# A change to a kernel

A Trainium2 kernel in raw Bass. Each change is traced through the code before it is run; then its result is given, and at the end why.

## The inputs

The reference program's inputs, by name, type and shape:

~~~text
x: float32 [8, 256, 512]
ctx_2048: float32 [8, 256, 512]
L0_xattn_Wq: float32 [512, 512]
L0_xattn_Wk: float32 [128, 512]
L0_xattn_Wv: float32 [128, 512]
L0_xattn_Wfc: float32 [512, 512]
L0_xattn_bfc: float32 [512]
L0_ffn_gate_weight: float32 [8, 512]
L0_ffn_gate_w: float32 [8, 352, 512]
L0_ffn_up_w: float32 [8, 352, 512]
L0_ffn_down_w: float32 [8, 512, 352]
L0_ffn_sh_gate_w: float32 [704, 512]
L0_ffn_sh_up_w: float32 [704, 512]
L0_ffn_sh_down_w: float32 [512, 704]
~~~

## The kernel

This version passes the check below. Parts that the changes do not touch are left out, as marked.

~~~python
from contextlib import ExitStack
import concourse.bass as bass
from concourse import mybir
F32 = mybir.dt.float32
BF16 = mybir.dt.bfloat16
I32 = mybir.dt.int32
F16 = mybir.dt.float16
ALU = mybir.AluOpType
ACT = mybir.ActivationFunctionType
AX = mybir.AxisListType
P = 128
D = 512
KD = D // P
BATCH, SEQ = 8, 256
T = BATCH * SEQ
TILES = T // P
HEADS, GROUPS, HD = 32, 8, 16
HPG = HEADS // GROUPS
SCALE = HD ** -0.5
# ... lines 20 to 25 left out
CUTS = 2 * (NE + SH)
# ... lines 27 to 33 left out
BLOCKS, BT = 4, 512
TPB = BT // P
# ... lines 36 to 38 left out
STACK = len(PARTS_Q) * HD
ROWS = STACK + 2
SIDES, SIDE = 2, P // 2
MG, HH, UB = 2, 2, BT // SEQ
UG = MG * UB
UNITS = BLOCKS * KD
NM = 2 * SIDES * MG * HH * UB
# ... lines 46 to 51 left out
VW = 32
FREE = 16
HELD = 5
CUTS_P2 = CUTS - 2 * HELD
# ... lines 56 to 58 left out
def build(nc, x, ctxT, wqT, wkvT, wfcT, bfc, gwT, wgu, wdn, out):
# ... lines 60 to 74 left out
    with ExitStack() as ctx:
        def sb(name, shape, dt=F32):
            return ctx.enter_context(nc.sbuf_tensor("sb_" + name, shape, dt))
        def sem(name):
            return ctx.enter_context(nc.semaphore(name))
        psum = ctx.enter_context(nc.psum_tensor("psum", [P, 8 * 512], F32))
        bank = [psum[:, i * 512:(i + 1) * 512] for i in range(8)]
# ... lines 82 to 85 left out
        def words(at, n):
            return weights[:, at:at + n]
        weights16 = weights[:].bitcast(F16)
        def dn_raw(slot):
            return words(DN0 + slot * DN_W, DN_W)
        def dn_place(e, part):
            at = 2 * (DN0 + e * DN_W if e < NE else SHDN0 + (e - NE) * DN_W) + part * DN_W
            return weights16[:, at:at + DN_W]
        def cut_place(h):
            e = h // 2
            at = 2 * (GU0 + e * GU_W if e < NE else SHGU0 + (e - NE) * GU_W) + h % 2 * HALF
            return weights16[:, at:at + HALF], weights16[:, at + GU_W:at + GU_W + HALF]
        q_words, k_words, v_words, p_words = MG * HH * BT // 2, MG * BT // 2, TPB * GROUPS * VW, 2 * HPG * SEQ
        P3_0 = SHGU0 - (KD * D + 4 * D + D)
        at = 0
        q_st = [words(at + s * q_words, q_words).bitcast(F16).rearrange("p (g h t) -> p g h t", g=MG, h=HH) for s in range(4)]
        at += 4 * q_words
        probs = [words(at + s * p_words, p_words).rearrange("p (k n) -> p k n", k=2) for s in range(2)]
        at += 2 * p_words
        v_res = [words(at + n * v_words, v_words).rearrange("p (a g c) -> p a g c", a=TPB, g=GROUPS) for n in range(BLOCKS)]
        at += BLOCKS * v_words
        P1_0 = at
        assert at <= GU0 + HELD * GU_W
        at = DN0 + (NE - HELD) * DN_W
# ... lines 110 to 116 stand in the diff
        at += 2 * KD * BT
        cxT = [words(at + s * KD * BT, KD * BT).rearrange("p (k t) -> p k t", k=KD) for s in range(2)]
        at += 2 * KD * BT
        assert at <= SHGU0 + SH * (GU_W + DN_W)
        at = P1_0
        wq_sb = words(at, KD * D).rearrange("p (k n) -> p k n", k=KD)
        at += KD * D
        wkv_sb = words(at, KD * 2 * P).rearrange("p (k n) -> p k n", k=KD)
        at += KD * 2 * P
        wq_words = words(at, KD * D)
        wq16 = wq_words.bitcast(F16).rearrange("p (s k n) -> p s k n", s=2, k=KD)
        at += KD * D
        parts = [words(at + s * BT, BT).bitcast(F16).rearrange("p (s t) -> p s t", s=2) for s in range(3)]
        at += 3 * BT
        max_stage = [words(at + s * HALF, HALF) for s in range(4)]
        at += 4 * HALF
        assert at <= KV_0
        assert P1_0 + HALF <= GU0 + HELD * GU_W
        stage_p2 = [words(P1_0, HALF), words(P3_0 + KD * D, HALF)]
        stage_p3 = [words(KV_0 + s * HALF, HALF) for s in range(2)] + [words(DN0 + DN_W, HALF)]
        assert KV_0 + 2 * HALF <= P3_0
        at = P3_0
        wfc_sb = words(at, KD * D).rearrange("p (k n) -> p k n", k=KD)
        at += KD * D
        a_in = [words(at + s * D, D) for s in range(2)]
        at += 2 * D
        oT = [words(at + s * D, D).rearrange("p (k t) -> p k t", k=KD) for s in range(2)]
        at += 2 * D
        bfc_sb = words(at, D)
        at += D
        assert at == SHGU0
# ... lines 148 to 170 left out
        half_max = sb("half_max", [P, CUTS])
        w_max = sb("w_max", [P, NE + SH])
        w_max_all = sb("w_max_all", [NE + SH, 1])
        w_exp = sb("w_exp", [P, NE + SH], I32)
        w_scale_i = sb("w_scale_i", [P, NE + SH], I32)
        w_inv_i = sb("w_inv_i", [P, NE + SH], I32)
        w_scale, w_inv = w_scale_i[:].bitcast(F32), w_inv_i[:].bitcast(F32)
        inv_slot = sb("inv_slot", [P, SLOTS + 1, 2])
        inv_now = sb("inv_now", [P, 2, 2])
        stats = sb("stats", [P, TPB, 6])
        y_scale = stats[:, 0, 0:4]
        mv = sb("mv", [P, TPB, 2])
        var_e = sb("var_e", [P, TPB])
        std = sb("std", [P, TPB])
        rs_a = sb("rs_a", [P, TPB])
        rs_b = sb("rs_b", [P, TPB])
        rstd = sb("rstd", [P, TPB])
        attn_u = [row(i).rearrange("p (a n) -> p a n", a=TPB) for i in range(2)]
        o_raw = [rows[:, at:at + SEQ] for at in (2 * D, 2 * D + SEQ, 5 * D, 5 * D + SEQ)]
# ... lines 190 to 196 stand in the diff
        kq_scale, kq_inv, exp_scale = small(112, 5), small(120, 5), small(128, BLOCKS)
        kq_row = [small(136 + s * P, P)[0:1] for s in range(2)]
        mvs = [mv[:], small(400, 2 * TPB).rearrange("p (a c) -> p a c", c=2)]
        rstds, warm = [rstd[:], small(408, TPB)], small(416, TPB)
        wq_squares = small(420, 2)
        WQ = BLOCKS
        w_max_first = small(136 + P, P)[0:NE + SH]
        nm = [rows[0:NM, 4 * D + s * P:4 * D + (s + 1) * P].bitcast(F16)
              .rearrange("p (s t) -> p s t", s=2) for s in range(2)]
        MXT = 2 * P
        res_in, x2_sb, xn2_sb = [row(0), row(1)], [row(2), row(3)], [row(4), row(5)]
        lnT = [row(6), row(7)]
        xb_sb = lnT
        ln16 = [zero_row[:].bitcast(F16), ln16_sb[:].bitcast(F16)]
        w_max_rows = row(6)[0:NE + SH, 0:P]
        tok_in, xT, mid, late = [row(0), row(1)], [row(2), row(3)], [row(4), row(5)], [row(6), row(7)]
        slot_in = late
        first_xT = [a.bitcast(F16) for a in a_in[0:2]]
# ... lines 215 to 217 left out
        gather_1, gather_2, res_out = [[words((TILES * j + q) * D, D) for q in range(TILES)] for j in range(3)]
# ... lines 219 to 260 left out
        dn_high, dn_scaled, dn_cut = sem("dn_high"), sem("dn_scaled"), sem("dn_cut")
        h_raw, h_square, h_factor, h_rooted = sem("h_raw"), sem("h_square"), sem("h_factor"), sem("h_rooted")
        y_factor, h_high, h_cut = sem("y_factor"), sem("h_high"), sem("h_cut")
        hT_ld = [sem(f"hT_ld{s}") for s in range(2)]
        consts = sem("consts")
        step = sem("step")
        pstep = sem("pstep")
        x_ld = [sem(f"x_ld{s}") for s in range(3)]
        c_ld = [sem(f"c_ld{s}") for s in range(2)]
        c_first = [sem(f"c_first{k}") for k in range(KD)]
        var_done, std_done, ln_done = sem("var_done"), sem("std_done"), sem("ln_done")
        xT_ready, xT_free = sem("xT_ready"), sem("xT_free")
        kq_ready, v_ready, v_free = sem("kq_ready"), sem("v_ready"), sem("v_free")
        part1, rest_done = sem("part1"), sem("rest_done")
        xT_high, ln_scales, ln_pool = sem("xT_high"), sem("ln_scales"), sem("ln_pool")
        wq_square, wq_high, wq_low = sem("wq_square"), sem("wq_high"), sem("wq_low")
        kq_max_done, kq_t, kq_all_done, kq_row_done, kq_tt, kq_read, kq_scaled = (
            sem("kq_max_done"), sem("kq_t"), sem("kq_all_done"), sem("kq_row_done"), sem("kq_tt"), sem("kq_read"), sem("kq_scaled"))
        parts_st = [sem(f"parts_st{b}") for b in range(3)]
# ... lines 280 to 286 stand in the diff
        attn_done = sem("attn_done")
        attn_st = [sem(f"attn_st{s}") for s in range(2)]
        a_ld, A_SEEN = (kq_t, kq_all_done, kq_row_done, kq_tt), BLOCKS + 1
        r_ld = [sem(f"r_ld{s}") for s in range(2)]
        ota_ready, ota_evac, fc_ready, xb_done = sem("ota_ready"), sem("ota_evac"), sem("fc_ready"), sem("xb_done")
        xb_ld = [sem(f"xb_ld{s}") for s in range(2)]
        xb_st = [sem(f"xb_st{s}") for s in range(2)]
        x2_done, ln2_done = sem("x2_done"), sem("ln2_done")
        lnt_ready, lnt_evac, gate_ready, gate_evac = sem("lnt_ready"), sem("lnt_evac"), sem("gate_ready"), sem("gate_evac")
        x2_stored = [sem(f"x2_stored{s}") for s in range(2)]
        xn2_stored = [sem(f"xn2_stored{s}") for s in range(2)]
        lnt_stored = [sem(f"lnt_stored{s}") for s in range(2)]
        max_ld = [sem(f"max_ld{s}") for s in range(4)]
        half_max_done, w_max_done, w_max_t, w_max_b0, w_max_b, w_max_tt, scale_done = (
            sem("half_max_done"), sem("w_max_done"), sem("w_max_t"), sem("w_max_b0"), sem("w_max_b"), sem("w_max_tt"), sem("scale_done"))
        gu_ld = [sem(f"gu_ld{s}") for s in range(3)]
        gu_first, gu_scaled, gu_cut, gu_cut_v = sem("gu_first"), sem("gu_scaled"), sem("gu_cut"), sem("gu_cut_v")
        ln16_done, xt_first, x_cut_high = sem("ln16_done"), sem("xt_first"), sem("x_cut_high")
        soft_in, soft_exp, sel_done, pre_ready, slots_done, offs_done = (
            sem("soft_in"), sem("soft_exp"), sem("sel_done"), sem("pre_ready"), sem("slots_done"), sem("offs_done"))
        wq_ld, NM_SEEN = nm_in[0:2], (16, 16, 0, 0)
        wq_squared, SOFT_SEEN = soft_in, 2
        iotas, hot_ready, table_ready, toks_done = sem("iotas"), sem("hot_ready"), sem("table_ready"), sem("toks_done")
        dn_ld_last, FC_SEEN = w_fc, 48
        x2_ld, sx_ld, MAX_SEEN = max_ld[0:2], max_ld[2:4], 16 * CUTS // 4
        SX_SEEN = MAX_SEEN + 16 * EARLY // 2
        base_st = [sem(f"base_st{s}") for s in range(2)]
        g_ready, u_ready, sil_done = sem("g_ready"), sem("u_ready"), sem("sil_done")
        dn_done, y_evac = sem("dn_done"), sem("y_evac")
        slot_ld = [sem(f"slot_ld{s}") for s in range(2)]
        xt_ready, xt_evac = sem("xt_ready"), sem("xt_evac")
        y_st = [sem(f"y_st{s}") for s in range(2)]
        lx_ld, LX_SEEN = c_ld, (16, 32)
        cx2_ld, CX2_SEEN = c_first, 32
        gat_ld = [sem(f"gat_ld{q}") for q in range(4)]
        out_done = sem("out_done")
        out_st, OUT_SEEN = x_ld + [w_q], (32, 16, 16, 0)
        B0, C0 = PA, PA + PB
        GU_BANKS = [(0, 1), (2, 3)]
        Y_BANKS = [4, 5]
# ... lines 327 to 332 stand in the diff
            return 2 * m + 1 if m < 2 else 2 * m + 2
        def shared_inv(c):
            return w_inv[:, NE + c:NE + c + 1]
        block = ctx.enter_context(nc.Block())
        @block.sync
        def _(sp):
            def load_ctx(n):
                s = n % 2
                if n >= 2:
                    sp.wait_ge(v_ready, n - 1)
                if n == 0:
                    for k in range(KD):
                        sp.dma_start(wkv_sb[:, k, :], wkvT[:, k, :]).then_inc(c_first[k], 16)
                        sp.dma_start(cxT[s][:, k, :], ctxT[n, :, k, :]).then_inc(c_first[k], 16)
                else:
                    sp.dma_start(cxT[s], ctxT[n]).then_inc(c_ld[s], 16)
            def load_x_block(n):
                if n >= 3:
                    sp.wait_ge(xT_ready, TPB * (n - 2))
# ... lines 352 to 382 left out
            def load_unit(n, m):
                for side in range(SIDES):
                    for i in range(len(PARTS_Q)):
                        at = SIDE * side + HD * i
                        sp.dma_start(
                            q_st[m][at:at + HD].rearrange("d g h t -> d (g h t)"),
                            q_parts[PARTS_Q[i], m, bass.ds(n, 1)]
                            .rearrange("o (d a x) t -> (o a) d (x t)", d=HD, a=SIDES)[side]).then_inc(st_ld[m], 16)
                        sp.dma_start(
                            k_st[m][at:at + HD].rearrange("d g t -> d (g t)"),
                            k_parts[PARTS_K[i], bass.ds(n, 1)]
                            .rearrange("o (d a x) t -> (o a) d (x t)", d=HD, a=KD)[m]).then_inc(st_ld[m], 16)
            first_units = {(1, 2): 0, (2, 1): 1, (2, 3): 2, (3, 2): 3}
            for n in range(BLOCKS):
# ... lines 397 to 400 left out
                for l in range(KQ):
# ... lines 402 to 404 left out
                    if (n, l) in first_units:
                        if n == 1:
                            for b in range(3):
                                sp.wait_ge(parts_st[b], FREE + 16 * len(range(b, KQ, 3)))
                            sp.wait_ge(kones, 2 * 4)
                        load_unit(0, first_units[n, l])
            for b in range(3):
                sp.wait_ge(parts_st[b], FREE + 16 * len(range(b, BLOCKS * KQ, 3)))
            sp.wait_ge(kq_ready, KQ * BLOCKS)
            def nm_rows(v):
                sp.wait_ge(nm_done, v + 1)
# ... lines 416 to 418 left out
            def store_attn(u):
                sp.wait_ge(attn_done, UG * (u + 1))
                n, m = u // KD, u % KD
                sp.dma_start(attn_dram[n * TPB:(n + 1) * TPB, :, m * P:(m + 1) * P].rearrange("a p c -> p a c"),
                             attn_u[u % 2]).then_inc(attn_st[u % 2], 16)
# ... lines 424 to 427 left out
            for u in range(1, UNITS - 3):
                nm_rows(u + 1)
                sp.wait_ge(pv_ready, u * UG)
# ... lines 431 to 436 left out
            for u in range(12, 16):
                if u + 2 < UNITS:
                    nm_rows(u + 2)
                for i in {12: (0, 1, 2), 13: (3, 4), 14: (6, 7, 8)}.get(u, ()):
                    load_ring(i)
                if u == 15:
                    sp.wait_ge(attn_st[0], FREE + 16 * BATCH)
# ... lines 444 to 447 left out
                if u == 13:
                    for s in range(2):
                        sp.wait_ge(attn_st[s], FREE + 16 * 2)
                    sp.wait_ge(gu_cut, CUTS_P2)
# ... lines 452 to 459 left out
            sp.wait_ge(attn_st[1], FREE + 16 * BATCH)
# ... lines 461 to 491 left out
            for t in range(TILES - 2, TILES):
# ... lines 493 to 495 left out
                sp.wait_ge(lnt_stored[t % 2], FREE + 16)
# ... lines 497 to 508 left out
            for s in range(2):
                sp.wait_ge(lnt_stored[s], FREE + 16 * TILES // 2)
                sp.wait_ge(x2_stored[s], FREE + 16 * TILES // 2)
                sp.wait_ge(xn2_stored[s], FREE + 16 * TILES // 2)
# ... lines 513 to 616 left out
        def _(pool):
# ... lines 618 to 635 left out
            for n in range(BLOCKS):
                nc.gpsimd.memset(v_res[n], 0.0).then_inc(v_ones, 1)
                pool.wait_ge(v_ones, 2 * n + 1)
                nc.gpsimd.memset(v_res[n][:, :, :, HD:HD + 1], 1.0).then_inc(v_ones, 1)
# ... lines 640 to 648 left out
                    nc.gpsimd.tensor_scalar(x_in[n % 3][:, a, :], x_in[n % 3][:, a, :], mvs[n % 2][:, a, 0:1],
                                            rstds[n % 2][:, a:a + 1], ALU.subtract, ALU.mult).then_inc(ln_pool, 1)
            cut_order = list(range(2 * HELD, CUTS)) + list(range(2 * HELD))
            def load_cut(c):
                h = cut_order[c]
                nc.gpsimd.dma_start(stage_p2[c % 2], wgu[h // 2, :, h % 2 * HALF:(h % 2 + 1) * HALF]).then_inc(gu_ld[c % 2], 16)
            def load_held(h):
                nc.gpsimd.dma_start(stage_p3[h % 3], wgu[h // 2, :, h % 2 * HALF:(h % 2 + 1) * HALF]).then_inc(gu_ld[h % 3], 16)
            def scaled_weights(c):
                return stage_p2[c % 2] if c < CUTS_P2 else stage_p3[(c - CUTS_P2) % 3], w_scale[:, cut_order[c] // 2:cut_order[c] // 2 + 1]
            def scale_weights(c):
                stage, scale = scaled_weights(c)
                pool.wait_ge(gu_first, c + 1)
                nc.gpsimd.tensor_tensor(stage, stage, scale.broadcast_to([P, HALF]), ALU.mult).then_inc(gu_scaled, 1)
            def pool_cuts(c):
                return c + 1 if c < CUTS_P2 else CUTS_P2 + (c - CUTS_P2) // 2 + 1
            def second_part(c):
                stage, _ = scaled_weights(c)
                high, low = cut_place(cut_order[c])
# ... lines 668 to 682 stand in the diff
                pool.wait_ge(parts_st[b], FREE + 16 * len(range(b, BLOCKS * KQ, 3)))
            for c in range(2):
                load_cut(c)
            def load_x(t):
                if t >= 2:
                    pool.wait_ge(xb_st[t % 2], t // 2 * 16)
                nc.gpsimd.dma_start(xb_sb[t % 2], x_tiles[t]).then_inc(xb_ld[t % 2], 16)
            def add_bias(t):
                pool.wait_ge(xb_ld[t % 2], t // 2 * 16 + 16)
                nc.gpsimd.tensor_tensor(xb_sb[t % 2], xb_sb[t % 2], bfc_sb, ALU.add).then_inc(xb_done, 1)
                pool.wait_ge(xb_done, t + 1)
# ... lines 694 to 706 stand in the diff
                for j, raw in enumerate(pieces):
                    scaled = nc.gpsimd.tensor_tensor(raw, raw, dn_scale[:, e:e + 1].broadcast_to([P, n]), ALU.mult)
                scaled.then_inc(dn_scaled, 1)
                pool.wait_ge(dn_scaled, count)
                for j, raw in enumerate(pieces):
                    part = nc.gpsimd.tensor_tensor(dn_place(e, 1)[:, j * n:(j + 1) * n], raw,
                                                   dn_place(e, 0)[:, j * n:(j + 1) * n], ALU.subtract)
                part.then_inc(dn_cut, 1)
            pool.wait_ge(attn_done, UNITS * UG)
            pool.wait_ge(dn_max_done, NE + SH)
            for h in range(3):
                load_held(h)
            for c in range(CUTS_P2, CUTS):
                h = c - CUTS_P2
                if h % 2 == 0:
                    scale_weights(c)
                    second_part(c)
                else:
# ... lines 725 to 741 left out
            for s in range(2):
                pool.wait_ge(xn2_stored[s], FREE + 16 * TILES // 2)
            for m in range(SLOTS):
                gather_slot(m)
            for s in range(2):
                pool.wait_ge(y_st[s], FREE + 16 * ((SLOTS + 1 - s) // 2))
            for q in range(2 * EARLY):
# ... lines 749 to 751 left out
                elif q > 0:
# ... lines 753 to 758 left out
        def _(act):
            act.dma_start(x_in[0], x_blocks[0]).then_inc(x_ld[0], 16)
            for stored in parts_st + lnt_stored:
                act.sem_inc(stored, FREE)
            act.wait_ge(consts, 2)
            def cut_first(n, l):
# ... lines 765 to 768 left out
                act.wait_ge(parts_st[par], FREE + 16 * uses)
# ... lines 770 to 778 left out
            def neg_max_rows(v, s, par):
                act.wait_ge(nm_done, v + 1)
# ... lines 781 to 792 left out
            def v_out(n):
                act.wait_ge(v_ready, n + 1)
                act.wait_ge(v_ones, 2 * n + 2)
                nc.scalar.copy(v_res[n][:, :, :, 0:HD],
# ... lines 797 to 817 left out
                v_out(n)
                cut_first(n, 0)
                if n == BLOCKS - 1:
                    neg_max_rows(0, 0, 0)
                for i in range(SQUARES[n][0]):
                    square_half(h)
                    h += 1
                if n < 2:
                    std_block(1 + n)
                for l in range(1, KQ):
                    cut_first(n, l)
                    for i in range(SQUARES[n][l]):
                        square_half(h)
                        h += 1
                    if n == 1 and l == 2:
                        std_block(3)
                        nc.scalar.activation(warm, ident[:, 0:TPB], ACT.Exp)
            def attn_out(G):
                act.wait_ge(pv_ready, G + 1)
# ... lines 837 to 842 stand in the diff
                nc.scalar.reg_load(exp_by[n], exp_scale[0:1, n:n + 1].bitcast(I32))
            for G in range(UNITS * UG):
                n = G // (UG * KD)
                for f in range(FILLS):
                    kt, pair = f // 2, f % 2
                    act.wait_ge(st_ready, G * FILLS + (f + 1))
                    if f == 0 and G >= 2:
                        act.wait_ge(pv_ready, G - 1)
                    nc.scalar.activation(probs[G % 2][:, kt, pair * 512:(pair + 1) * 512], bank[4 + f % 2], ACT.Exp,
# ... lines 852 to 858 stand in the diff
            def lnt_out(t, s, stored):
                act.wait_ge(lnt_ready, t + 1)
                act.wait_ge(lnt_stored[s], stored * 16 + FREE)
                nc.scalar.activation(ln16[s][:, 0:D], bank[4 + s][:], ACT.Copy, scale=X_SCALE)
                nc.scalar.copy(lnT[s], bank[4 + s][:]).then_inc(lnt_evac, 1)
            def gate_out(t, s):
                act.wait_ge(gate_ready, t + 1)
                nc.scalar.copy(logits[:, bass.ds(t, 1), :], bank[6 + s][:, 0:NE].unsqueeze(1)).then_inc(gate_evac, 1)
            def std2(t):
                act.wait_ge(var_done, t + (BLOCKS + 1))
                nc.scalar.activation(std[:, 0:1], var_e[:, 0:1], ACT.Sqrt).then_inc(std_done, 1)
            for s in range(2):
                act.wait_ge(xb_st[s], 16 * TILES // 2)
            ot_evac(0, 0)
            for t in range(2):
                ot_evac(t + 1, (t + 1) % 2)
                std2(t)
            def dn_first(e, pieces):
                for j, raw in enumerate(pieces):
# ... lines 878 to 880 left out
            def first_part(h):
                act.wait_ge(gu_ld[h % 3], (16 * CUTS_P2 // 2 if h % 3 < 2 else 0) + h // 3 * 16 + 16)
                nc.scalar.activation(cut_place(h)[0], stage_p3[h % 3], ACT.Copy,
                                     scale=w_scale[:, h // 2:h // 2 + 1]).then_inc(gu_first, 1)
            for t in range(2, TILES):
# ... lines 886 to 891 left out
                if t - 2 < 2 * HELD:
                    first_part(t - 2)
# ... lines 894 to 940 left out
            assert TOTAL % 2 == 1 and B0 % 2 == 0 and C0 % 2 == 1
# ... lines 942 to 970 left out
            nc.scalar.copy(hT[0][:, 0, :, :], last_hT[0]).then_inc(h_high, 1)
        @block.tensor
        def _(pe):
# ... lines 974 to 988 left out
            def project_q(n, m, between=None):
# ... lines 990 to 995 left out
                if n == BLOCKS - 1 and Q_BANKS[n][m] == 3:
                    pe.wait_ge(nm_done, 1)
# ... lines 998 to 1012 left out
            def max_fill(v, s, j, qt, banks=(0, 2)):
                two = banks[0] != banks[1]
                if not (isinstance(v, int) and v == 0 and j == 0 and qt == 0):
                    pe.wait_ge(max_done, v * (2 * UG) + (2 * j + qt - (1 if two else 0)))
                g, b = j // UB, j % UB
# ... lines 1018 to 1027 left out
            def max_transpose(v, par, to):
                pe.wait_ge(max_done, v * (2 * UG) + 2 * UG)
                nc.tensor.transpose(bank[to][0:NM, MXT:MXT + P], mx[par], ident[:]).then_inc(mxt_ready, 1)
# ... lines 1031 to 1080 left out
            def score_fill(G, f):
                u, j = G // UG, G % UG
                s, g, b, kt, side = u % 4, j // UB, j % UB, f // 2, f % 2
# ... lines 1084 to 1086 left out
                nc.tensor.matmul(bank[4 + side].rearrange("p (h t) -> p h t", h=HH),
                                 k_st[s][lo:hi, g, b * SEQ + kt * P:b * SEQ + (kt + 1) * P],
                                 q_st[s][lo:hi, g, :, b * SEQ:(b + 1) * SEQ], start=True, stop=True,
                                 tile_position=(lo, 0)).then_inc(st_ready, 1)
            def pv_part(G, kt):
                u, j = G // UG, G % UG
                g, b = j // UB, j % UB
                pe.wait_ge(exp_done, G * FILLS + 2 * kt + 2)
                if kt == 0 and G > 0:
                    pe.wait_ge(pv_evac, G)
                v_now = v_res[u // KD][:, b * UB + kt, MG * (u % KD) + g, :]
                for c in range(HPG):
                    mm = nc.tensor.matmul(bank[6][VW * c:VW * (c + 1), 0:SEQ], v_now,
                                          probs[G % 2][:, kt, c * SEQ:(c + 1) * SEQ],
                                          start=(kt == 0), stop=(kt == 1), tile_position=(0, VW * c))
                if kt == 1:
                    mm.then_inc(pv_ready, 1)
            def pair_transpose(G):
                pe.wait_ge(pv_evac, G + 2)
# ... lines 1106 to 1112 stand in the diff
                    for qt in range(2):
                        tr = nc.tensor.transpose(bank[7][:, (2 * b + qt) * P:(2 * b + qt + 1) * P],
                                                 o_raw[(G + b) % 4][:, qt * P:(qt + 1) * P], ident[:])
                tr.then_inc(ot_ready, 1)
            pe.wait_ge(rest_done, KQ * BLOCKS + 1)
            unit_ready(2, 2, 0)
            max_fill(2, 2, 0, 0)
            pe.wait_ge(rest_done, KQ * BLOCKS + 4)
            pe.wait_ge(v_free, BLOCKS + 1)
            pe.wait_ge(nm_in[0], 32 + NM_SEEN[0])
            for f in range(2):
                score_fill(0, f)
            for G in range(UNITS * UG):
                u, j = G // UG, G % UG
                has_max, has_next = u + 2 < UNITS, u + 1 < UNITS
                score_fill(G, 2)
                if has_max and G > 0:
                    if j == 0:
                        unit_ready(u + 2, (u + 2) % 4, (u + 2) // 4)
                    max_fill(u + 2, (u + 2) % 4, j, 0)
                score_fill(G, 3)
                if G > 0:
                    pv_part(G - 1, 1)
                if j % 2 == 1 and G > 2:
                    pair_transpose(G - 3)
                if G + 1 < UNITS * UG:
                    if j == UG - 1:
                        pe.wait_ge(nm_in[(u + 1) % 4], (u + 1) // 4 * 32 + 32 + NM_SEEN[(u + 1) % 4])
                    score_fill(G + 1, 0)
                if has_max:
                    if G == 0:
                        pe.wait_ge(rest_done, KQ * (BLOCKS + 1))
                    max_fill(u + 2, (u + 2) % 4, j, 1)
                if G + 1 < UNITS * UG:
# ... lines 1147 to 1153 stand in the diff
                    pe.wait_ge(w_max_done, 1)
                    pe.wait_ge(nm_done, 2)
                    nc.tensor.transpose(bank[7][0:NE + SH, 0:P], w_max[:], ident[:]).then_inc(w_max_t, 1)
                if G == 2:
                    pe.wait_ge(w_max_b, 1)
                    nc.tensor.transpose(bank[7][:, P:P + NE + SH], w_max_first,
                                        ident[0:NE + SH, 0:NE + SH]).then_inc(w_max_tt, 1)
# ... lines 1161 to 1167 stand in the diff
                pe.wait_ge(a_ld[r], n * 16 + (16 + A_SEEN))
                if not (isinstance(t, int) and t < 2):
                    pe.wait_ge(ota_evac, t - 1)
                for k in range(KD):
                    tr = nc.tensor.transpose(bank[s][:, k * P:(k + 1) * P], a_in[r][:, k * P:(k + 1) * P], ident[:])
                tr.then_inc(ota_ready, 1)
            def out_project(t, s):
                pe.wait_ge(ota_evac, t + 1)
                if not (isinstance(t, int) and t < 2):
                    pe.wait_ge(x2_done, t - 1)
                for k in range(KD):
                    mm = nc.tensor.matmul(bank[2 + s][:], oT[s][:, k, :], wfc_sb[:, k, :],
                                          start=(k == 0), stop=(k == KD - 1))
                mm.then_inc(fc_ready, 1)
            def ln_transpose(t, s):
                pe.wait_ge(ln2_done, t + 1)
                if not (isinstance(t, int) and t < 2):
                    pe.wait_ge(ln16_done, t - 1)
                for k in range(KD):
# ... lines 1187 to 1267 left out
            pe.wait_ge(gu_cut, CUTS_P2)
# ... lines 1269 to 1342 left out
            assert SLOTS % 2 == 1
# ... lines 1344 to 1381 left out
        def _(dve):
# ... lines 1383 to 1390 left out
            def newton(link, n, r):
                v, sd, a, b = var_e[:, 0:n], std[:, 0:n], rs_a[:, 0:n], rs_b[:, 0:n]
                link(nc.vector.reciprocal(a, sd))
# ... lines 1394 to 1405 left out
            for stored in attn_st + x2_stored + xn2_stored + y_st:
                dve.sem_inc(stored, FREE)
# ... lines 1408 to 1428 left out
            def reduce(v, par, j, qt, banks=(0, 2)):
                dve.wait_ge(max_ready, v * (2 * UG) + (2 * j + qt + 1))
                to = mx[par].rearrange("p (a g h b q) -> p a g h b q", a=SIDES, g=MG, h=HH, b=UB)
                nc.vector.tensor_reduce(to[:, :, j // UB, :, j % UB, qt],
# ... lines 1433 to 1439 left out
            def top_of_all(i, at):
# ... lines 1441 to 1443 left out
                nc.vector.tensor_copy(kq_row[i % 2], kq_all[i % 2].broadcast_to([1, P])).then_inc(kq_row_done, 1)
# ... lines 1445 to 1471 left out
            def neg_max_part(v, par, at=7):
# ... lines 1473 to 1475 left out
                nc.vector.tensor_scalar(nm[par][:, 0, :], bank[at][0:NM, MXT:MXT + P], -1.0 / ONE, None,
                                        ALU.mult).then_inc(nm_first, 1)
                dve.wait_ge(nm_first, v + 1)
                nc.vector.scalar_tensor_tensor(nm[par][:, 1, :], bank[at][0:NM, MXT:MXT + P], -1.0 / ONE, nm[par][:, 0, :],
                                               ALU.mult, ALU.subtract).then_inc(nm_done, 1)
# ... lines 1481 to 1486 left out
            for n in range(BLOCKS):
# ... lines 1488 to 1512 left out
                        xT_rest(n, a)
                    top_of_all(n + 1, bank[4])
                    xT_rest(n, 3)
                    top_scale(n + 1, n, bank[4])
                    exp_factor(n)
                    cut_rest(n, 0)
                if n < 2:
                    norm_block(1 + n)
                for l in range(1, KQ):
                    if v >= 0:
                        reduce(v, v, l - 1, 0, (6, 6))
                        if l > 1:
                            cut_rest(n, l - 1)
                        reduce(v, v, l - 1, 1, (6, 6))
                    else:
                        cut_rest(n, l)
                    if n == 1 and l == 2:
                        norm_block(3)
# ... lines 1531 to 1548 stand in the diff
                                        apply_absolute_value=True).then_inc(dn_max_done, 1)
            assert CUTS == KQ * BLOCKS
            link = chain(links)
            def expert_scales():
                dve.wait_ge(w_max_tt, 1)
                link(nc.vector.tensor_scalar(w_max[:], bank[7][:, P:P + NE + SH], 2.0 ** -100, None, ALU.max))
                link(nc.vector.tensor_scalar(w_exp[:], w_max[:].bitcast(I32), 0.5, float(127 << 22), ALU.mult, ALU.add))
                link(nc.vector.tensor_scalar(w_exp[:], w_exp[:], 0x7F800000, None, ALU.bitwise_and))
                nc.vector.tensor_scalar(w_scale_i[:], w_exp[:], -1.0, float((2 * 127 + TOP_EXP) << 23), ALU.mult, ALU.add)
                nc.vector.tensor_scalar(w_inv_i[:], w_exp[:], float((TOP_EXP + 10) << 23), None,
                                        ALU.subtract).then_inc(scale_done, 1)
            for G in range(UNITS * UG):
                u, j = G // UG, G % UG
                has_max, has_next = u + 2 < UNITS, u + 1 < UNITS
                if not has_max:
                    dn_abs_max((u - UNITS + 2) * UG + j)
                if has_max:
                    reduce(u + 2, u % 2, j, 0)
# ... lines 1567 to 1573 stand in the diff
                                            ALU.max).then_inc(w_max_done, 1)
                    dve.wait_ge(w_max_t, 1)
                    nc.vector.tensor_reduce(w_max_all[:], bank[7][0:NE + SH, 0:P], AX.X, ALU.max).then_inc(w_max_b0, 1)
                    dve.wait_ge(w_max_b0, 1)
                    nc.vector.tensor_copy(w_max_first, w_max_all[:].broadcast_to([NE + SH, P])).then_inc(w_max_b, 1)
                if has_max:
                    reduce(u + 2, u % 2, j, 1)
                if G == 2:
# ... lines 1582 to 1588 stand in the diff
                nc.vector.scalar_tensor_tensor(ln16[s][:, D:2 * D], bank[4 + s], X_SCALE, ln16[s][:, 0:D],
                                               ALU.mult, ALU.subtract).then_inc(ln16_done, 1)
            def residual_norm(t, s, n):
                link = chain(t * LN2_STEPS + links)
                dve.wait_ge(fc_ready, t + 1)
                dve.wait_ge(r_ld[s], n * 16 + 16)
                dve.wait_ge(x2_stored[s], n * 16 + FREE)
                nc.vector.tensor_tensor(x2_sb[s], bank[2 + s][:], res_in[s], ALU.add).then_inc(x2_done, 1)
                dve.wait_ge(x2_done, t + 1)
                link(nc.vector.bn_stats(stats[:, 0, :], x2_sb[s]))
                link(nc.vector.bn_aggr(mv[:, 0, :], stats[:, 0, :]))
                nc.vector.tensor_scalar(var_e[:, 0:1], mv[:, 0, 1:2], EPS, None, ALU.add).then_inc(var_done, 1)
                if not (isinstance(t, int) and t < 2):
                    cut_rows(t - 2, s)
                dve.wait_ge(std_done, t + (BLOCKS + 1))
                newton(link, 1, rstd[:, 0:1])
                dve.wait_ge(xn2_stored[s], n * 16 + FREE)
                nc.vector.tensor_scalar(xn2_sb[s], x2_sb[s], mv[:, 0, 0:1], rstd[:, 0:1],
                                        ALU.subtract, ALU.mult).then_inc(ln2_done, 1)
# ... lines 1608 to 1619 left out
            nc.vector.tensor_copy(w_max_rows, dn_max_all[:].broadcast_to([NE + SH, P])).then_inc(w_max_b, 1)
# ... lines 1621 to 1624 left out
            def second_part(h):
                dve.wait_ge(gu_first, CUTS_P2 + h + 1)
                high, low = cut_place(h)
                nc.vector.scalar_tensor_tensor(low, stage_p3[h % 3], w_scale[:, h // 2:h // 2 + 1], high,
                                               ALU.mult, ALU.subtract).then_inc(gu_cut_v, 1)
            for t in range(2, TILES):
                residual_norm(t, t % 2, t // 2)
                if t % 2 == 1 and t < 2 * HELD + 2:
                    second_part(t - 2)
            cut_rows(TILES - 2, 0)
            link = route_link = chain(links + LN2_STEPS * TILES)
            def bc(ap, axis, n):
                shape = list(ap.shape)
                return ap.unsqueeze(axis).broadcast_to(shape[:axis] + [n] + shape[axis:])
# ... lines 1639 to 1643 left out
            def hidden_factor(w, par):
# ... lines 1645 to 1648 left out
                nc.vector.reciprocal(h_root[:, par:par + 1], h_scale[:, par:par + 1]).then_inc(h_rooted, 1)
# ... lines 1650 to 1669 left out
            def softmax_out():
                dve.wait_ge(soft_exp, 1)
                link(nc.vector.tensor_reduce(t_tile[:, 1, :], score, AX.X, ALU.add))
                link(nc.vector.reciprocal(t_tile[:, 2, :], t_tile[:, 1, :]))
# ... lines 1674 to 1677 left out
            def compare_groups():
                for s in range(2):
                    dve.wait_ge(xn2_stored[s], FREE + 16 * TILES // 2)
                    dve.wait_ge(lnt_stored[s], FREE + 16 * TILES // 2)
# ... lines 1682 to 1707 left out
            def running_sums():
# ... lines 1709 to 1712 left out
                src, dst, d = run_a, run_b, 1
                while d < TILES:
                    nc.vector.tensor_copy(dst[:, 0:d, :], src[:, 0:d, :])
                    link(nc.vector.tensor_tensor(dst[:, d:, :], src[:, d:, :], src[:, 0:TILES - d, :], ALU.add))
                    src, dst, d = dst, src, 2 * d
                return src, tot, pre
            def expert_tiles(src):
                full = cmp_a[:, 0:NE * TILES].rearrange("p (e t) -> p e t", e=NE)
                link(nc.vector.tensor_scalar(run_c, iota_f[:, 0:TILES], float(P), None, ALU.mult))
                link(nc.vector.tensor_tensor(full, bc(src[:, TILES - 1, :], 2, TILES), bc(run_c, 1, NE), ALU.is_gt))
# ... lines 1723 to 1733 left out
            def place(src, tot, pre):
                link(nc.vector.tensor_tensor(pos, src[:], tot, ALU.subtract))
# ... lines 1736 to 1834 left out
            sums = running_sums()
            early_low(4)
            expert_tiles(sums[0])
            early_hidden(5)
            tile_ends = expert_starts()
            place(*sums)
# ... lines 1841 to 1889 left out
            def slot_result(m, s, n):
                dve.wait_ge(dn_done, m + (B0 + 1))
                dve.wait_ge(y_factor, m + (B0 + 1))
                dve.wait_ge(y_st[s], n * 16 + FREE)
# ... lines 1894 to 2032 left out
def _inputs(x, ctx, Wq, Wk, Wv, Wfc, bfc, gate, gate_w, up_w, down_w, sh_gate, sh_up, sh_down):
# ... lines 2034 to 2036 left out
    def dims_first(w):
        return np.ascontiguousarray(w.reshape(GROUPS, HD, D).transpose(1, 0, 2).reshape(-1, D))
    def sides_first(w):
        return np.ascontiguousarray(w.reshape(KD, MG, SIDES, HH, HD, D).transpose(0, 4, 2, 1, 3, 5).reshape(-1, D))
# ... lines 2041 to 2070 left out
~~~

## The check

Each version is built for the chip and then run in the instruction-level simulator with its race detector on. The run must end, and the outputs must be finite and agree with the reference within bounds. A version can fail by a data race, a semaphore race, a deadlock, NaN or inf, wrong values, a read of memory that it has not written, or a refusal by the build. The simulator fills memory that was never written with NaN and refuses most reads of bytes that still belong to an earlier tile.

## Change 1, to the kernel above

~~~diff
--- before.py
+++ after.py
@@ -110,7 +110,8 @@
         KV_0 = at
         k_st = [words(at + s * k_words, k_words).bitcast(F16).rearrange("p (g t) -> p g t", g=MG) for s in range(4)]
         at += 4 * k_words
-        assert at <= P3_0
+        o_t = [words(at + s * D, D).rearrange("p (a h c) -> p a h c", a=TPB, c=VW) for s in range(2)]
+        assert at + 2 * D <= P3_0
         x_in = [words(at + s * TPB * D, TPB * D).rearrange("p (a d) -> p a d", a=TPB) for s in range(3)]
         at += 3 * TPB * D
         xnT = [words(at + s * KD * BT, KD * BT).bitcast(F16).rearrange("p (s k t) -> p s k t", s=2, k=KD) for s in range(2)]
@@ -190,7 +191,7 @@
         def small(at, n):
             return rows[:, 3 * D + at:3 * D + at + n]
         mx = [small(s * NM, NM) for s in range(2)]
-        o_rec = small(2 * NM, TPB * HPG).rearrange("p (a h) -> p a h", a=TPB)
+        o_rec = [small(at, TPB * HPG).rearrange("p (a h) -> p a h", a=TPB) for at in (2 * NM, 424)]
         kq_max, kq_top = small(80, 5), small(96, 5)
         kq_all = [small(88 + s, 1)[0:1] for s in range(2)]
         kq_exp, kq_scale_i, kq_inv_i = small(104, 5).bitcast(I32), small(112, 5).bitcast(I32), small(120, 5).bitcast(I32)
@@ -280,7 +281,7 @@
         st_ld = [sem(f"st_ld{s}") for s in range(4)]
         kones, v_ones = sem("kones"), sem("v_ones")
         max_ready, max_done, mxt_ready = sem("max_ready"), sem("max_done"), sem("mxt_ready")
-        ot_ready = sem("ot_ready")
+        ot_ready, ot_copied = sem("ot_ready"), sem("ot_copied")
         nm_first, nm_done, rec_done = sem("nm_first"), sem("nm_done"), sem("rec_done")
         nm_in = [sem(f"nm_in{s}") for s in range(4)]
         st_ready, exp_done, pv_ready, pv_evac = sem("st_ready"), sem("exp_done"), sem("pv_ready"), sem("pv_evac")
@@ -327,6 +328,7 @@
         last_hT = [bank[6 + a].bitcast(F16)[:, 0:FP].rearrange("p (j t) -> p j t", j=NF) for a in range(2)]
         XT_BANK, FIRST_ROWS = 7, 4
         TOTAL = PA + PB + PC
+        PAIRS = UNITS * UG // UB
         def early_done(m):
             return 2 * m if m < 3 else 2 * m - 1
         def late_done(m):
@@ -668,15 +670,31 @@
                 pool.wait_ge(gu_scaled, pool_cuts(c))
                 nc.gpsimd.tensor_tensor(low, stage, high, ALU.subtract).then_inc(gu_cut, 1)
                 pool.wait_ge(gu_cut, pool_cuts(c))
-            def cut_weights(c):
+            def first_part(c):
                 stage, scale = scaled_weights(c)
                 high, _ = cut_place(cut_order[c])
                 pool.wait_ge(gu_ld[c % 2], 16 * (c // 2 + 1))
                 nc.gpsimd.tensor_tensor(high, stage, scale.broadcast_to([P, HALF]), ALU.mult).then_inc(gu_first, 1)
-                scale_weights(c)
-                second_part(c)
-                if c + 2 < CUTS_P2:
-                    load_cut(c + 2)
+            def cut_step(i):
+                c = i // 3
+                if i % 3 == 0:
+                    first_part(c)
+                elif i % 3 == 1:
+                    scale_weights(c)
+                else:
+                    second_part(c)
+                    if c + 2 < CUTS_P2:
+                        load_cut(c + 2)
+            def normalise(p):
+                u, g = p // MG, p % MG
+                pool.wait_ge(rec_done, p + 1)
+                pool.wait_ge(ot_copied, p + 1)
+                if g == 0:
+                    pool.wait_ge(attn_st[u % 2], u // 2 * 16 + FREE)
+                nc.gpsimd.tensor_tensor(
+                    attn_u[u % 2][:, :, g * HPG * HD:(g + 1) * HPG * HD].rearrange("p a (h d) -> p a h d", d=HD),
+                    o_t[p % 2][:, :, :, 0:HD], o_rec[p % 2].unsqueeze(3).broadcast_to([P, TPB, HPG, HD]),
+                    ALU.mult).then_inc(attn_done, UB)
             pool.wait_ge(kq_ready, KQ * BLOCKS)
             pool.wait_ge(scale_done, 1)
             for b in range(3):
@@ -694,13 +712,25 @@
                 nc.gpsimd.dma_start(xb_dram[t], xb_sb[t % 2]).then_inc(xb_st[t % 2], 16)
             pool.wait_ge(w_fc, 48)
             load_x(0)
-            for t in range(TILES):
-                if t < CUTS_P2:
-                    pool.wait_ge(nm_done, t + 3)
-                    cut_weights(t)
-                if t + 1 < TILES:
-                    load_x(t + 1)
-                add_bias(t)
+            done_cuts = done_bias = 0
+            for u in range(UNITS):
+                cuts = (3 if u in (2, 5, 8, 11) else 2) if u < 13 else 0
+                biases = {2: 0, 5: 0, 8: 0, 11: 0, 13: 3, 14: 4, 15: 0}.get(u, 1)
+                for i in range(cuts):
+                    if i == 1 and u > 0:
+                        normalise(2 * u - 1)
+                    cut_step(done_cuts)
+                    done_cuts += 1
+                if cuts == 0:
+                    normalise(2 * u - 1)
+                for i in range(biases):
+                    if done_bias + 1 < TILES:
+                        load_x(done_bias + 1)
+                    add_bias(done_bias)
+                    done_bias += 1
+                normalise(2 * u)
+            normalise(PAIRS - 1)
+            assert done_cuts == 3 * CUTS_P2 and done_bias == TILES
             def dn_second(e, count, pieces):
                 pool.wait_ge(dn_high, count)
                 n = DN_W // len(pieces)
@@ -837,6 +867,11 @@
                 if G >= 4:
                     act.wait_ge(ot_ready, G // 2 - 1)
                 nc.scalar.copy(o_raw[G % 4], bank[6][:, 0:SEQ]).then_inc(pv_evac, 1)
+            def copy_pair(p):
+                act.wait_ge(ot_ready, p + 1)
+                if p >= 2:
+                    act.wait_ge(attn_done, UB * (p - 1))
+                nc.scalar.copy(o_t[p % 2], bank[7].rearrange("p (a h c) -> p a h c", a=TPB, c=VW)).then_inc(ot_copied, 1)
             exp_by = [nc.scalar.alloc_register(f"exp_by{n}") for n in range(BLOCKS)]
             act.wait_ge(rest_done, KQ * BLOCKS + 1)
             for n in range(BLOCKS):
@@ -852,7 +887,10 @@
                                          scale=exp_by[n]).then_inc(exp_done, 1)
                 if G > 0:
                     attn_out(G - 1)
+                if G % 2 == 1 and G > 2:
+                    copy_pair((G - 3) // 2)
             attn_out(UNITS * UG - 1)
+            copy_pair(PAIRS - 1)
             def ot_evac(t, s):
                 act.wait_ge(ota_ready, t + 1)
                 nc.scalar.copy(oT[s], bank[s][:].rearrange("p (k t) -> p k t", k=KD)).then_inc(ota_evac, 1)
@@ -1106,7 +1144,8 @@
                 if G == 0:
                     pe.wait_ge(scale_done, 1)
                 else:
-                    pe.wait_ge(attn_done, G)
+                    pe.wait_ge(ot_copied, G // UB)
+                    pe.wait_ge(rec_done, G // UB)
                 if G % UG == 2:
                     pe.wait_ge(nm_done, min(G // UG + 3, UNITS))
                 for b in range(UB):
@@ -1147,7 +1186,8 @@
                     score_fill(G + 1, 1)
                 if j == 0 and has_next:
                     if G > 0:
-                        pe.wait_ge(attn_done, G - 2)
+                        pe.wait_ge(ot_copied, (G - 2) // UB)
+                        pe.wait_ge(rec_done, (G - 2) // UB)
                     max_transpose(u + 1, (u + 1) % 2, 7)
                 pv_part(G, 0)
                 if G == 1:
@@ -1161,7 +1201,8 @@
             LAST = UNITS * UG - 1
             pv_part(LAST, 1)
             pair_transpose(LAST - 1)
-            pe.wait_ge(attn_done, LAST + 1)
+            pe.wait_ge(ot_copied, PAIRS)
+            pe.wait_ge(rec_done, PAIRS)
             pe.wait_ge(w_fc, 48)
             def ot_transpose(t, r, n):
                 s = r % 2
@@ -1531,18 +1572,11 @@
                 if v >= 0:
                     cut_rest(n, KQ - 1)
             links = first_link.count[0]
-            def normalise(G):
-                u, g = G // UG, G % UG // UB
-                dve.wait_ge(ot_ready, G // 2 + 1)
-                if g == 0:
-                    dve.wait_ge(attn_st[u % 2], u // 2 * 16 + FREE)
-                src = bank[7].rearrange("p (a h c) -> p a h c", a=TPB, c=VW)
-                nc.vector.reciprocal(o_rec, src[:, :, :, HD]).then_inc(rec_done, 1)
-                dve.wait_ge(rec_done, G // 2 + 1)
-                nc.vector.tensor_tensor(
-                    attn_u[u % 2][:, :, g * HPG * HD:(g + 1) * HPG * HD].rearrange("p a (h d) -> p a h d", d=HD),
-                    src[:, :, :, 0:HD], o_rec.unsqueeze(3).broadcast_to([P, TPB, HPG, HD]),
-                    ALU.mult).then_inc(attn_done, UB)
+            def sums(p):
+                dve.wait_ge(ot_ready, p + 1)
+                if p >= 2:
+                    dve.wait_ge(attn_done, UB * (p - 1))
+                nc.vector.reciprocal(o_rec[p % 2], bank[7].rearrange("p (a h c) -> p a h c", a=TPB, c=VW)[:, :, :, HD]).then_inc(rec_done, 1)
             def dn_abs_max(i):
                 dve.wait_ge(ring_ld[i % 3], 16 * (i // 3 + 1))
                 nc.vector.tensor_reduce(dn_max[:, i:i + 1], dn_raw(i % 3), AX.X, ALU.max,
@@ -1567,7 +1601,7 @@
                 if j == 0 and has_next:
                     neg_max_part(u + 1, (u + 1) % 2)
                 if j % 2 == 1 and G > 2:
-                    normalise(G - 3)
+                    sums((G - 3) // 2)
                 if G == 1:
                     dve.wait_ge(half_max_done, CUTS)
                     nc.vector.tensor_reduce(w_max[:], half_max[:].rearrange("p (e h) -> p e h", h=2), AX.X,
@@ -1582,7 +1616,7 @@
                     expert_scales()
             links += link.count[0]
             dn_abs_max(2 * UG)
-            normalise(UNITS * UG - 2)
+            sums(PAIRS - 1)
             dn_abs_max(2 * UG + 1)
             def cut_rows(t, s):
                 dve.wait_ge(lnt_evac, t + 1)
~~~

### Trace

**Step 1. The diff, hunk by hunk.**
- Words: `o_t` is two 512-word tiles at `KV_0 + 4 * k_words`; `at` does not advance, so `x_in` starts on the same words.
- Small row: `o_rec` becomes two 16-word pieces, at 2·NM = 64 and at 424.
- Semaphores: `ot_copied` is new. Constant: `PAIRS` = 64/2 = 32.
- Pool: `cut_weights` splits into `first_part`, `scale_weights`, `second_part`; `normalise(p)` is new. The schedule loop replaces the tile loop and drops `pool.wait_ge(nm_done, t + 3)`.
- ACT: `copy_pair` copies bank 7 into `o_t`.
- PE: three waits on `attn_done` become waits on `ot_copied` and `rec_done`.
- DVE: `normalise` becomes `sums`, a reciprocal out of bank 7 into `o_rec`.

**Step 2. Does `o_t` hit live words?** `k_words` is MG·BT/2 = 512, so `o_t` covers KV_0+2048 to KV_0+3072. It lies over `x_in[0]`, last used for block 3. ACT reaches `copy_pair` only after `act.wait_ge(rest_done, KQ * BLOCKS + 1)`, behind the projections fed by those blocks. Later, `stage_p3` starts at `KV_0`, but `load_held` follows `pool.wait_ge(attn_done, UNITS * UG)`, which needs every read of `o_t`. The assert keeps `o_t` below `P3_0`. No overlap in time shows.

**Step 3. Is `o_rec` clear of its neighbours?** The pieces are 64..79 and 424..439. `kq_max` starts at 80, `wq_squares` is 420..421, `warm` 416..419, and `kq_row` ends at 391. The `nm` tiles start at 4·D, past 3·D+439. The printed small pieces are clear; lines 215 to 217 are not shown.

**Step 4. Slots of `o_t` and `o_rec`.** For p = 0 and 1 there is no wait and each slot is new. For p = 2, ACT and DVE wait `attn_done >= 2`, which is `normalise(0)` complete; for p = 31 they wait 60, which is `normalise(29)`. Pool alone increments, by `UB` = 2, in order of p. Before reading, Pool waits `rec_done, p + 1` and `ot_copied, p + 1`. Every column of `o_t` is written from a full bank. The reuse is closed.

**Step 5. The Pool schedule.** Cut steps: 13 units of 2 plus 4 extra = 30 = 3·`CUTS_P2`, with CUTS = KQ·BLOCKS = 20 and CUTS_P2 = 10 (`SQUARES` is not shown, but 20 agrees with KQ = 5). Biases: 9 in units 0..12, then 3 and 4, total 16 = TILES. Pairs: unit 0 does 0; unit 1 does 1, 2; unit 15 does 29, 30; the tail does 31. The order is complete. Operands of `normalise` are all SBUF, so GpSimd may read them.

**Step 6. Does dropping the `nm_done` wait expose the cut destinations?** They lie over phase 1 buffers such as `wq16`, `parts` and `max_stage`. Pool still waits `kq_ready, KQ * BLOCKS`, `scale_done, 1` and all three `parts_st`. `scale_done` comes from DVE at G = 2, after `half_max_done, CUTS` and after PE has entered the attention loop. Those uses are therefore over; no other use appears in the printed lines.

**Step 7. Can the four engines block one another?** For p = 0, PE transposes at G = 3 after `pv_evac` 2, which ACT gives at its G = 2. ACT's `copy_pair(0)` and DVE's `sums(0)` follow at G = 3. A middle pair, p = 12 at G = 27, needs `attn_done` 22, i.e. `normalise(10)`, in Pool's block u = 5. Pool's intervening cuts depend on its own loads and semaphores. The last, p = 31, needs `pv_evac` 64 from `attn_out(63)`, issued before `copy_pair(31)`. SP's `gu_cut, CUTS_P2` at u = 13 is met in Pool's unit 12. `normalise(24)` needs the store of unit 10, issued in SP lines not shown. `w_fc` is awaited before the first `normalise`; its issue is not shown either. No cycle is visible.

**Step 8. Writes into bank 7.** `pair_transpose(2)` waits `ot_copied >= 1` and `rec_done >= 1`: both readers of pair 0. `max_transpose` at G = 4 waits (4−2)/2 = 1 on both, and one pair has been transposed by then. At G = 60 it waits 29, and pairs 0..28 are out. The `nm_done` wait at arguments 4k+2 holds back the next overwrite until `neg_max_part` has read. PE against either reader is ordered.

**Step 9. Are the two readers of bank 7 ordered against each other?** ACT: `act.wait_ge(ot_ready, p + 1)`, then `nc.scalar.copy(o_t[p % 2], bank[7]...)`. DVE: `dve.wait_ge(ot_ready, p + 1)`, then `nc.vector.reciprocal(o_rec[p % 2], bank[7]...)`. Both start on the same increment. Their only other wait is the same `attn_done` value. ACT does not wait `rec_done`; DVE does not wait `ot_copied`. Pool and PE wait on both, but only afterwards. So for pair 0 at G = 3, and for each of the 32 pairs, ScalarE and VectorE may read all four quadrants of bank 7 together.

The Trainium skill's page "PSUM — Partial Sum Buffer" says two different engines on one bank and quadrant at once collide, a read against a read included, with wrong data for the readers. Before the change DVE alone read these transposes, so no such pair existed there. Two reads are no ordinary memory hazard; this is a fault only as a bank conflict, and the skill does not say how the simulator's detector treats two reads.

**Step 10. Remaining places.** `sums` is later rebound by `sums = running_sums()`, after its last call, which is harmless. One more semaphore is taken; the total cannot be formed from the printed lines.

**Step 11. Weighing.** Slots, counts and the cross-engine cycle close. The one fault left is the unordered pair of reads of bank 7, first met at pair 0. The forecast is a PSUM bank conflict, with real doubt over whether read against read is reported; if it is not, the version should pass.

Verdict before the run: it fails with a data race (chance of passing: 47 in 100).

### Result

The version failed with a data race.

~~~text
PsumBankConflict: PSUM bank conflict (core 0): Activation READ(psum) and the earlier DVE READ(psum) both use PSUM bank 7, partitions 0-31, and nothing orders them: the earlier instruction is DVE instruction #187 and engine Activation is only synchronized with DVE instructions through #185.
Prior Instruction I-8942 : DVE Reciprocal wait:S[ot_ready]>=1 out=[dt.float32@sb_rows_set+1600:[[4096, 128], [1, 16]]] in=[dt.float32@psum_set+3600:[[4096, 128], [32, 16]]]  update:S[rec_done]++1
Current Instruction I-2022 : ACT TensorCopy wait:S[ot_ready]>=1 out=[dt.float32@sb_weights_set+29184:[[43520, 128], [1, 512]]] in=[dt.float32@psum_set+3584:[[4096, 128], [1, 512]]]  update:S[ot_copied]++1
~~~

## Trying a fix

Step 9 found this fault. The current instruction is `copy_pair(0)`'s copy on Activation, the prior one DVE #187, the reciprocal of `sums(0)`; Activation knows DVE only through #185. One reader must await the other. Making DVE wait on `ot_copied` adds no wait to ACT.

~~~diff
--- before.py
+++ after.py
@@ -1574,5 +1574,5 @@
             links = first_link.count[0]
             def sums(p):
-                dve.wait_ge(ot_ready, p + 1)
+                dve.wait_ge(ot_copied, p + 1)
                 if p >= 2:
                     dve.wait_ge(attn_done, UB * (p - 1))
~~~

`ot_copied` at p + 1 follows the copy and, through it, PE's transposes, so the reciprocal meets neither. PE's existing waits on both counts keep the next pair behind both reads. The risk is a cycle: at odd G, ACT needs only PE work issued before `pair_transpose(G - 3)` and earlier `attn_done`, so none shows. Left-out users of bank 7 or of the small row could still hide a second fault; passing is likelier. Chance of passing: 80 in 100.

The patched version passed the check.

The pass confirms that ordering each reciprocal after ACT's copy clears the conflict; the patched version was not run on a chip. It cures the fault and gives up the overlap of the two reads. The forecast's "ACT needs only PE work issued before `pair_transpose(G - 3)`" is false: `copy_pair` waits `ot_ready, p + 1`, which that transpose itself gives. No cycle follows: the transposes of pair p wait for earlier evacuations, for `ot_copied` and `rec_done` of earlier pairs and for earlier DVE work, never for `copy_pair(p)` or `sums(p)`, and the run ended.

## Why change 1 failed

The rule comes from the Trainium skill's page on PSUM: two engines on one bank and quadrant collide, read against read included. Before the change, DVE's `normalise` alone read these transposes. On a chip the failing version would be harmed if the reads overlap: the page measured ScalarE-read with VectorE-read raising `PSUM_COLLISION` on every execute in its overlapping streams, mostly with wrong data.

The trace in hindsight. The forecast was right, and step 9 decided it.

Step 8 is false in "At G = 60 it waits 29": at G = 60, u is 15 and `has_next` is 15 + 1 < 16, false, so `max_transpose` is not called. Its last call is at G = 56, waiting (56 − 2) // 2 = 27, with pairs 0 to 26 transposed by then. The conclusion on PE ordering is unaffected.

The result settles the doubt in steps 9 and 11: the checker does report read against read. Steps 6 and 7 leaned partly on left-out lines for older buffers, SP stores and the `w_fc` loads; the pass of the patched version shows no fault there.

To carry over. When a change splits one PSUM reader into readers on ScalarE and VectorE, check that a wait orders the two reads of each bank and quadrant against each other, because a shared producer semaphore starts both and read against read still collides.
